# A change to a kernel

A Trainium2 kernel in raw Bass. Each change is traced through the code before it is run; then its result is given, and at the end why.

## The inputs

From the reference program:

~~~python
kernel_name = 'mk_prb_d2_jaxref_r8_49e8df'
~~~

The reference program's inputs, by name, type and shape:

~~~text
L0_attn_x: float32 [16, 256, 128]
L0_attn_Wqkv: float32 [384, 128]
L0_attn_Wout: float32 [128, 128]
L0_ffn_wg: float32 [128, 8]
L0_ffn_W: float32 [8, 128, 128]
L0_ffn_b: float32 [8, 128]
L1_attn_Wqkv: float32 [384, 128]
L1_attn_bqkv: float32 [384]
L1_attn_Wout: float32 [128, 128]
L1_attn_bout: float32 [128]
L1_attn_Wgate: float32 [128, 128]
L1_attn_bgate: float32 [128]
L1_attn_pos_bias: float32 [38, 16]
L1_ffn_gate_w: float32 [128, 8]
L1_ffn_gate_b: float32 [8]
L1_ffn_w1: float32 [8, 128, 512]
L1_ffn_b1: float32 [8, 512]
L1_ffn_w2: float32 [8, 512, 128]
L1_ffn_b2: float32 [8, 128]
L1_ffn_ws1: float32 [128, 512]
L1_ffn_bs1: float32 [512]
L1_ffn_ws2: float32 [512, 128]
L1_ffn_bs2: float32 [128]
~~~

## The kernel

This version passes the check below. Parts that the changes do not touch are left out, as marked.

~~~python
from contextlib import ExitStack
import concourse.bass as bass
from concourse import mybir
F32 = mybir.dt.float32
BF16 = mybir.dt.bfloat16
I32 = mybir.dt.int32
ALU = mybir.AluOpType
ACT = mybir.ActivationFunctionType
AX = mybir.AxisListType
P = 128
B, T, D = 16, 256, 128
H, DK = 16, 8
# ... lines 13 to 20 left out
HROWS = 48
# ... lines 22 to 25 left out
BLK = 64
NB = T // BLK
PAIRS = H // 2
VW = 32
UNITS = 5
VB = 4
TWO_ONES = 1.0019378662109375
PAIR_BLOCKS = ((0, 0), (1, T), (3, 2 * T - BLK))
RANK_BLOCKS = ((3, 0), (2, T), (0, 2 * T - BLK))
TOTAL = 2 * B
OFFSETS = tuple(range(33)) + (48, 64, 96, 128, 192)
MASKED = -1e30
LINE = T + BLK
HID = 512
HC = HID // P
SLOTS = 2 * P
BLOCKS = 2 * B * T // SLOTS + E
EARLY, EARLY1 = 12, 8
FRONT = 1
FIRST_EXPERTS = NS - 3
AT_ONCE = 4
def build(nc, x, wqkv0, wout0, wg0, w_exp0, b_exp0, wqkv1, bqkv1, wout1, bout1, wgate1, bgate1, pos_bias,
          gate_w, gate_b, w1, b1, w2, b2, ws1, bs1, ws2, bs2, out):
    scr_q = nc.dram_tensor("scr_q", (2, P, PAIRS * SC), BF16, kind="Internal").ap()
    scr_k = nc.dram_tensor("scr_k", (2, P, PAIRS * SC), BF16, kind="Internal").ap()
    scr_line = nc.dram_tensor("scr_line", (2, H, LINE), F32, kind="Internal").ap()
    x_slots = nc.dram_tensor("x_slots", (BLOCKS * SLOTS, D), F32, kind="Internal").ap()
    y_slots0 = nc.dram_tensor("y_slots0", (B * T, D), F32, kind="Internal").ap()
    y_slots = nc.dram_tensor("y_slots", (BLOCKS * SLOTS, D), F32, kind="Internal").ap()
    ctx = ExitStack()
    with ctx:
        def sb(name, shape, dt=F32):
            return ctx.enter_context(nc.sbuf_tensor(name, shape, dt))
        def sem(name):
            return ctx.enter_context(nc.semaphore(name))
        X = sb("X", [P, NT, D])
        XN = sb("XN", [P, NT, D])
# ... lines 63 to 68 stand in the diff
        w0T = sb("w0T", [P, E, P])
        bcol = sb("bcol", [P, E * HC + HC + 3])
        bqkg = sb("bqkg", [P, 3])
        bias_f = sb("bias_f", [3, 4, 2, BLK])
        bias_b = sb("bias_b", [3, 2, 2, BLK], BF16)
        bias_v = sb("bias_v", [3, 2, NB, BLK], BF16)
        ones3 = sb("ones3", [3, BLK], BF16)
        bias_g = sb("bias_g", [P, E])
        bdiag1 = sb("bdiag1", [4 * E + 2, ST, D])
        upper = sb("upper", [P, P])
        ones_sq = sb("ones_sq", [P, P])
        rank8 = sb("rank8", [P, E])
# ... lines 81 to 87 stand in the diff
        b0_all = tables[:, 4 * TW - E * D:4 * TW]
        at, block_bufs = 2 * TW, {}
        for name, width in (("x", 2 * D), ("w1", HID), ("w2", HC * D), ("xT", SLOTS), ("y", 2 * D), ("b1", HC)):
            for u in range(2):
                block_bufs[name, u] = tables[:, at:at + width]
                at += width
        picked = tables[:, 0:2 * NT * D].rearrange("p (t k d) -> p t k d", k=2, d=D)
        ws1_sb = sb("ws1_sb", [P, HID])
        ws2_sb = sb("ws2_sb", [P, HC, D])
        pbT = sb("pbT", [H, len(OFFSETS)])
        lines = tables[0:H, 0:2 * LINE].rearrange("h (a c) -> h a c", a=2)
        slot0 = sb("slot0", [P, E])
        steps16 = sb("steps16", [P, B * T // SLOTS])
        numbers = sb("numbers", [P, BLOCKS])
        filled = sb("filled", [P, E])
        totals_last = sb("totals_last", [P, E])
        n_blocks = sb("n_blocks", [P, E])
        ends = [sb(f"ends{i}", [P, E]) for i in range(2)]
        block_e = sb("block_e", [P, BLOCKS])
        block_at = sb("block_at", [P, BLOCKS], I32)
        slots_at = sb("slots_at", [P, 2, NT], I32)
        slot0_of = sb("slot0_of", [P, E])
        token = sb("token", [P, NT])
        kept = sb("kept", [P, NT])
        gate0 = sb("gate0", [P, NT])
        slots0_at = sb("slots0_at", [P, NT], I32)
        slots0_from = sb("slots0_from", [P, NT], I32)
        xstat = sb("xstat", [P, SC])
        wraw = xstat[:].rearrange("p (c n) -> p c n", c=4)
        comb = sb("comb", [P, NT + ST, E])
        comb_s = sb("comb_s", [P, ST, E])
        combT = sb("combT", [4 * E + 2, P])
        acc = [sb(f"acc{i}", [P, ST, D]) for i in range(2)]
        spare = acc[0][:].rearrange("p t d -> p (t d)")
# ... lines 122 to 132 left out
        smax = sb("smax", [P, NB, PAIRS])
        mrest = sb("mrest", [P, NB, PAIRS])
        mparts = sb("mparts", [P, NB, 3, PAIRS], BF16)
        mT = sb("mT", [3 * PAIRS, 2, T], BF16)
# ... lines 137 to 151 left out
        qs = [sb(f"qs{u}", [P, PAIRS, SC], BF16) for u in range(2)]
        ks = [sb(f"ks{u}", [P, PAIRS, SC], BF16) for u in range(2)]
        vals = [sb(f"vals{u}", [P, NB, PAIRS, VW]) for u in range(VB)]
# ... lines 155 to 162 left out
        psS = [ctx.enter_context(nc.psum_tensor(f"psS{i}", [P, 2, 512], F32)) for i in range(2)]
# ... lines 164 to 171 left out
        hi_done, rest_done, mid_done, lo_done = sem("hi_done"), sem("rest_done"), sem("mid_done"), sem("lo_done")
# ... lines 173 to 179 left out
        masks_done, ones_done = sem("masks_done"), sem("ones_done")
        late_in, later_in, wt1_ps, wt1_done = sem("late_in"), sem("later_in"), sem("wt1_ps"), sem("wt1_done")
        lines_done, lines_in = sem("lines_done"), sem("lines_in")
        key_table_in, query_table_in, pos_in = sem("key_table_in"), sem("query_table_in"), sem("pos_in")
        table_step, cap_done, m_in = sem("table_step"), sem("cap_done"), sem("m_in")
# ... lines 185 to 217 left out
        def normal_T(step, start=0, width=SC):
            return XNT[:, step % NS * SC + start:step % NS * SC + start + width]
# ... lines 220 to 223 left out
        x0, x0T, y0 = ([tables[:, 2 * TW + (2 * i + u) * CAP:2 * TW + (2 * i + u + 1) * CAP] for u in range(2)] for i in range(3))
        x_tiles = x.rearrange("b (t p) d -> p (b t) d", p=P)
        @block.sync
        def _(sp):
# ... lines 228 to 240 left out
            late(wraw1[:, 3, :], wout1)
            late(wraw1[:, 4, :], wgate1)
            for i in range(2):
                late(acc[i][:], w_exp0[4 * i:4 * i + 4].rearrange("e f h -> f e h"))
            late(brow[0:E * HC, :], b1.rearrange("e (c p) -> (e c) p", p=P))
            late(brow[E * HC:E * HC + HC, :], bs1.rearrange("(c p) -> c p", p=P))
            for c in range(2):
                sp.dma_start(brow[E * HC + HC + c:E * HC + HC + c + 1, :].rearrange("c (a d n) -> c a d n", a=2, d=DK),
                             bqkv1[c * P:(c + 1) * P].rearrange("(c n a d) -> c a d n", c=1, n=PAIRS, a=2),
                             allow_slow_non_contiguous=True).then_inc(late_in, 16)
            late(brow[E * HC + HC + 2:E * HC + HC + 3, :], bgate1.rearrange("(c p) -> c p", p=P))
            def spread(step):
                for w, scr, n in (("q", scr_q, 0), ("k", scr_k, 1)):
                    for i, (done, count) in enumerate(((hi_done, 2 * step + n + 1), (mid_done, 2 * step + n + 1), (lo_done, 2 * step + n + 1))):
                        sp.wait_ge(done, count)
                        first, copies, stride = PLACES[w][i]
                        for h2 in range(2):
                            sp.dma_start(bass.AP(tensor=scr.tensor,
                                                 offset=scr.offset + (P * (step % 2) + BLK * h2 + DK * first) * PAIRS * SC,
                                                 ap=[[SC, BLK], [DK * stride * PAIRS * SC, copies], [1, SC]]),
                                         bass.AP(tensor=parts[w][:].tensor,
                                                 offset=parts[w][BLK * h2:BLK * (h2 + 1), i, :].offset,
                                                 ap=[[3 * SC, BLK], [0, copies], [1, SC]])).then_inc(scratch_in, 16)
                sp.wait_ge(scratch_in, 192 * (step + 1))
            def load(step):
                if step >= 2:
                    sp.wait_ge(scored, 2 * UNITS * (step - 1))
                for scr, to in ((scr_q, qs), (scr_k, ks)):
                    for h2 in range(2):
                        rows = slice(BLK * h2, BLK * h2 + HROWS)
                        sp.dma_start(to[step % 2][rows].rearrange("r a t -> r (a t)"), scr[step % 2, rows, :]).then_inc(qk_in[step % 2], 16)
            def load_maxima(m):
                sp.wait_ge(negT_done, m + 1)
                n = m + B
# ... lines 275 to 283 stand in the diff
            load(0)
            spread(1)
            load(1)
            x_rows = x.rearrange("b t d -> (b t) d")
            def fill_slots(first, rows):
                sp.dma_start(x_slots[first:first + rows, :].rearrange("(p a) d -> p (a d)", p=P),
                             x_rows[0:rows, :].rearrange("(p a) d -> p (a d)", p=P)).then_inc(spare_in, 16)
            sp.wait_ge(lines_done, 1)
            sp.dma_start(scr_line.rearrange("a h c -> h a c"), lines).then_inc(lines_in, 16)
            sp.wait_ge(consts, 5)
            sp.dma_start(b0_all, b_exp0.rearrange("(a e) d -> a (e d)", a=1).to_broadcast([P, E * D])).then_inc(b0_in, 16)
            for h2 in range(2):
                later(bias_f[:, 0, h2, :].rearrange("a (b d) -> a b d", d=DK),
                      bass.AP(tensor=bqkv1.tensor, offset=bqkv1.offset + 2 * P + DK * h2, ap=[[0, 3], [2 * DK, PAIRS], [1, DK]]))
            later(bias_g[:], gate_b.rearrange("(a n) -> a n", a=1).to_broadcast([P, E]))
            later(wv1[:, P:P + E], gate_w)
            later(ws1_sb[:], ws1)
            later(ws2_sb[:], ws2.rearrange("(c p) n -> p c n", p=P))
            for t in range(ST):
                later(bdiag1[E * t:E * (t + 1), t, :], b2)
                later(bdiag1[4 * E:4 * E + 1, t, :], bs2.rearrange("(a n) -> a n", a=1))
                later(bdiag1[4 * E + 1:4 * E + 2, t, :], bout1.rearrange("(a n) -> a n", a=1))
            def body(s, first, last):
                if s + 2 < NS:
# ... lines 308 to 319 stand in the diff
            load(NS)
            spread(NS + 1)
            load(NS + 1)
            load_maxima(0)
            def body1(s, first, last):
                n = 2 * s
                if s + 2 < 2 * NS:
                    spread(s + 2)
                load_maxima(n + 1 - B)
                if not last:
                    load_maxima(n + 2 - B)
                if s + 2 < 2 * NS:
                    load(s + 2)
                rows = (BLOCKS * SLOTS - B * T) // 2
                if s - NS < 2:
                    fill_slots(B * T + (s - NS) * rows, rows)
            steps(body1, NS)
            def load_block(j, u):
                e = sp.value_load(block_at[0:1, bass.ds(j, 1)], min_val=0, max_val=E - 1)
                if not (isinstance(j, int) and j < 2):
                    sp.wait_ge(hidb_ps, HC * (j - 1))
                sp.dma_start(block_bufs["x", u].rearrange("p (a d) -> p a d", a=2),
                             x_slots[bass.ds(j * SLOTS, SLOTS), :].rearrange("(a p) d -> p a d", p=P)).then_inc(x_in[u], 16)
                sp.dma_start(block_bufs["w1", u], w1[bass.ds(e, 1)].rearrange("a p n -> (a p) n")).then_inc(x_in[u], 16)
            def load_second(j, u):
                e = sp.value_load(block_at[0:1, bass.ds(j, 1)], min_val=0, max_val=E - 1)
                if not (isinstance(j, int) and j < 2):
                    sp.wait_ge(yb_ps, j - 1)
                sp.dma_start(block_bufs["w2", u].rearrange("p (c n) -> p c n", c=HC),
                             w2[bass.ds(e, 1)].rearrange("a (c p) n -> p (a c) n", p=P)).then_inc(w2_in[u], 16)
            def store_block(j, u):
                sp.wait_ge(yb_done, j + 1)
                sp.dma_start(y_slots[bass.ds(j * SLOTS, SLOTS), :].rearrange("(a p) d -> p a d", p=P),
                             block_bufs["y", u].rearrange("p (a d) -> p a d", a=2)).then_inc(y_stored[u], 16)
# ... lines 354 to 380 left out
        def _(pool):
            pool.memset(ident[:], 0.0).then_inc(consts, 1)
# ... lines 383 to 385 left out
            pool.affine_select(out=ident[:], in_=ident[:], compare_op=ALU.not_equal, fill=1.0, base=0,
                               pattern=[[-1, P]], channel_multiplier=1).then_inc(masks_done, 1)
            pool.memset(minus_half[:], -0.5).then_inc(consts, 1)
            pool.affine_select(out=upper[:], in_=ones_sq[:], compare_op=ALU.is_gt, fill=0.0, base=0,
                               pattern=[[1, P]], channel_multiplier=-1).then_inc(masks_done, 1)
            pool.affine_select(out=triangle, in_=cap[:, 0:P], compare_op=ALU.is_ge, fill=0.0, base=0,
                               pattern=[[1, P]], channel_multiplier=-1).then_inc(cap_done, 1)
            pool.wait_ge(masks_done, 2)
            pool.tensor_copy(ident16[:], ident[:]).then_inc(masks_done, 1)
            pool.iota(slot0_of[:], pattern=[[CAP, E]], base=0, channel_multiplier=0, allow_small_or_imprecise_dtypes=True)
            pool.iota(token[:], pattern=[[P, NT]], base=B * T, channel_multiplier=1, allow_small_or_imprecise_dtypes=True)
            pool.iota(steps16[:], pattern=[[SLOTS, B * T // SLOTS]], base=0, channel_multiplier=0,
                      allow_small_or_imprecise_dtypes=True)
            pool.iota(numbers[:], pattern=[[1, BLOCKS]], base=0, channel_multiplier=0, allow_small_or_imprecise_dtypes=True)
            pool.memset(bdiag1[:], 0.0)
            def power(step):
                pool.wait_ge(var_done, step + 1)
                pool.tensor_tensor(rstd0[:], var_eps[:], minus_half[:], ALU.pow).then_inc(pow_done, 1)
            pool.wait_ge(consts, 4)
            power(0)
            pool.wait_ge(xn_done, 1)
            for u in range(VB):
                pool.memset(vals[u][:, :, :, 0:2 * DK], 0.0)
                pool.memset(vals[u][:, :, :, 2 * DK + 2:VW], 0.0)
            for u in range(2):
                last = pool.memset(ks[u][:].rearrange("p a t -> p (a t)").bitcast(F32), TWO_ONES)
            last.then_inc(consts, 1)
            def low(step):
                for n, w in enumerate("qk"):
                    pool.wait_ge(rest_done, 2 * step + n + 1)
                    pool.tensor_copy(parts[w][:, 1, :], rest[w][:]).then_inc(mid_done, 1)
                    pool.wait_ge(mid_done, 2 * step + n + 1)
                    pool.tensor_tensor(parts[w][:, 2, :], rest[w][:], parts[w][:, 1, :], ALU.subtract).then_inc(lo_done, 1)
            low(0)
            power(1)
            low(1)
            for step in range(2, 5):
# ... lines 423 to 438 stand in the diff
                    pool.wait_ge(slots0_done, 1)
                    pool.wait_ge(spare_in, 32)
                for t in range(start, end):
                    pool.indirect_dma_start(x_slots, bass.IndirectOffsetOnAxis(ap=slots0_at[:, t:t + 1], axis=0),
                                            XN[:, t, :], None).then_inc(slots0_in, 16)
            def load_expert(e):
                u = e % 2
                if e >= 2:
                    pool.wait_ge(x0_turned, e - 1)
                pool.dma_start(x0[u].rearrange("p (a d) -> p a d", d=D),
                               x_slots[e * CAP:(e + 1) * CAP, :].rearrange("(a p) d -> p a d", p=P)).then_inc(x0_in[u], 16)
            def store_expert(e):
                u = e % 2
                pool.wait_ge(y0_done, e + 1)
                pool.dma_start(y_slots0[e * CAP:(e + 1) * CAP, :].rearrange("(a p) d -> p a d", p=P),
                               y0[u].rearrange("p (a d) -> p a d", d=D)).then_inc(y0_stored[u], 16)
            def gather0(at):
                if at == 0:
                    for u in range(2):
                        pool.wait_ge(y0_stored[u], 16 * E // 2)
                if at >= 2:
                    pool.wait_ge(streamed, at - 1)
                for t in range(ST):
                    pool.indirect_dma_start(acc[at % 2][:, t, :], None, y_slots0,
                                            bass.IndirectOffsetOnAxis(ap=slots0_from[:, at * ST + t:at * ST + t + 1], axis=0))\
                        .then_inc(yg_in[at % 2], 16)
            def body(s, first, last):
                if s == 0:
                    power(5)
                    low(2)
                    power(6)
                    power(7)
# ... lines 471 to 477 stand in the diff
                    scatter0(8, 16)
                if s == 4:
                    scatter0(16, 24)
                    low(s + 2)
                    scatter0(24, NT)
                    pool.wait_ge(slots0_in, 16 * NT)
                    load_expert(0)
                    load_expert(1)
            steps(body)
            for e in range(2, E):
                load_expert(e)
                store_expert(e - 2)
            store_expert(E - 2)
            store_expert(E - 1)
            gather0(0)
            gather0(1)
            power(NS)
            gather0(2)
            low(NS)
            power(NS + 1)
            gather0(3)
            low(NS + 1)
            power(NS + 2)
            gather0(4)
            def scatter1(start, end):
                if start == 0:
                    pool.wait_ge(xn_done, 2 * NS)
                    pool.wait_ge(spare_in, 64)
                    pool.wait_ge(slots_done, 1)
                for t in range(start, end):
                    for k in range(2):
                        pool.indirect_dma_start(x_slots, bass.IndirectOffsetOnAxis(ap=slots_at[:, k, t:t + 1], axis=0),
                                                XN[:, t, :], None).then_inc(slots_in, 16)
# ... lines 511 to 533 left out
        def _(dve):
# ... lines 535 to 560 left out
            def split(step):
                for n, (w, ps) in enumerate((("q", psA), ("k", psB))):
                    dve.wait_ge(hi_done, 2 * step + n + 1)
                    if layer[0]:
                        dve.scalar_tensor_tensor(out=rest[w][:], in0=ps[:], scalar=bqkg[:, n:n + 1], in1=parts[w][:, 0, :],
                                                 op0=ALU.add, op1=ALU.subtract).then_inc(rest_done, 1)
                    else:
                        dve.tensor_tensor(rest[w][:], ps[:], parts[w][:, 0, :], ALU.subtract).then_inc(rest_done, 1)
            def clip(n, i):
                dve.wait_ge(exp_done, UNITS * n + i + 1)
                if i == 4:
                    to = probs[i].rearrange("p (a c) -> p a c", a=8)
                    top = bass.AP(tensor=cap[:].tensor, offset=cap[:].offset, ap=[[2 * T, P], [0, 8], [1, P]])
                else:
                    to = probs[i].rearrange("p (a c) -> p a c", a=2)
                    top = bass.AP(tensor=cap[:].tensor, offset=cap[:].offset, ap=[[2 * T, P], [0, 2], [1, 2 * T]])
                dve.scalar_tensor_tensor(out=to, in0=to, scalar=CLIP_LO, in1=top, op0=ALU.max, op1=ALU.min).then_inc(clipped, 1)
            def finish(u, n):
                dve.wait_ge(weighed, 3 * n + 3)
                dve.transpose(heads_T[:].rearrange("p a q r -> p (a q r)"), psN[u][:]).then_inc(heads_turned, 1)
                dve.wait_ge(heads_turned, n + 1)
                dve.reciprocal(rden[:], heads_T[:, :, :, 2 * DK:2 * DK + 2].rearrange("p a q h -> p q a h")).then_inc(rden_done, 1)
                dve.wait_ge(rden_done, n + 1)
                for a in range(2):
                    dve.tensor_tensor(divided[:, :, a], heads_T[:, a, :, 0:2 * DK].rearrange("p q (h d) -> p q h d", d=DK),
                                      bass.AP(tensor=rden[:].tensor, offset=rden[:, :, a, :].offset,
                                              ap=[[T // 8, P], [4, T // 32], [1, 2], [0, DK]]), ALU.mult).then_inc(divided_done, 1)
                dve.wait_ge(divided_done, 2 * n + 2)
                turned = divided[:].rearrange("p q a h d -> p (q a h d)")
                if layer[0]:
                    dve.transpose(ungated, turned).then_inc(ungated_done, 1)
                    dve.wait_ge(ungated_done, n + 1 - B)
                    dve.wait_ge(eg_out, n // 2 - NS + 1)
                    dve.wait_ge(out_ps, n)
                    dve.scalar_tensor_tensor(out=heads[:], in0=eg[n // 2 % 3][:, u * T:(u + 1) * T], scalar=1.0, in1=ungated,
                                             op0=ALU.add, op1=ALU.mult).then_inc(heads_done, 1)
                else:
                    if n:
                        dve.wait_ge(out_ps, n)
                    dve.transpose(heads[:], turned).then_inc(heads_done, 1)
            def add_out(n):
                dve.wait_ge(out_ps, n + 1)
                ps = psB if n % 2 else psA
                dst = X[:, 2 * (n % B):2 * (n % B) + 2, :]
                dve.tensor_tensor(dst, dst, ps[:, 0:2 * D].rearrange("p (t d) -> p t d", t=2), ALU.add).then_inc(x_done, 1)
            dve.wait_ge(x_first, 16)
            moments_of(0)
            normalise(0)
            for u in range(VB):
                for h2 in range(2):
# ... lines 611 to 616 stand in the diff
            dve.memset(combT[4 * E:4 * E + 2, :], 1.0)
            dve.memset(comb[:, NT:, :], 0.0)
            dve.memset(lines, MASKED).then_inc(lined, 1)
            dve.wait_ge(lined, 1)
            dve.wait_ge(pos_in, 16)
            run = 33
            here, back = BLK - 1, T - 1
            dve.tensor_copy(lines[:, 1, here:here + run], pbT[:, 0:run])
            dve.tensor_copy(lines[:, 0, back - run + 1:back + 1],
                            bass.AP(tensor=pbT[:].tensor, offset=pbT[:].offset + run - 1, ap=[[len(OFFSETS), H], [-1, run]]))
            for n in range(run, len(OFFSETS)):
                dve.tensor_copy(lines[:, 1, here + OFFSETS[n]:here + OFFSETS[n] + 1], pbT[:, n:n + 1])
                last = dve.tensor_copy(lines[:, 0, back - OFFSETS[n]:back - OFFSETS[n] + 1], pbT[:, n:n + 1])
            last.then_inc(lines_done, 1)
            split(0)
            dve.wait_ge(x_rest, 16)
            moments_of(1)
            normalise(1)
            split(1)
            dve.wait_ge(x_last, 16)
            for step in range(2, 5):
                moments_of(step)
                normalise(step)
            dve.wait_ge(cap_done, 1)
            for h2 in range(2):
                rows = slice(BLK * h2, BLK * (h2 + 1))
                for _, at in PAIR_BLOCKS:
                    last = dve.tensor_copy(cap[rows, at:at + BLK], triangle[rows, rows])
            last.then_inc(cap_done, 1)
            dve.wait_ge(cap_done, 2)
            count = [0]
            def link(instruction):
                count[0] += 1
# ... lines 650 to 672 left out
            def choose0():
# ... lines 674 to 677 left out
                link(dve.tensor_tensor(rt[1], logit0[:], wide3(rs[0]), ALU.subtract))
# ... lines 679 to 716 left out
            def split_bias():
# ... lines 718 to 720 left out
                dve.tensor_tensor(bias_f[:, 1], bias_f[:, 0], bias_b[:, 0], ALU.subtract).then_inc(bias_step, 1)
# ... lines 722 to 724 left out
                dve.tensor_tensor(bias_f[:, 2], bias_f[:, 1], bias_b[:, 1], ALU.subtract).then_inc(bias_step, 1)
                dve.tensor_scalar(bias_f[:, 3], bias_b[:, 0], ident[0:3, 0:1], None, ALU.mult).then_inc(bias_step, 1)
                dve.wait_ge(bias_step, 5)
                dve.scalar_tensor_tensor(out=bias_f[:, 0], in0=bias_b[:, 1], scalar=ident[0:3, 1:2], in1=bias_f[:, 3],
                                         op0=ALU.mult, op1=ALU.add).then_inc(bias_step, 1)
                dve.wait_ge(bias_step, 6)
                dve.scalar_tensor_tensor(out=bias_f[:, 3], in0=bias_f[:, 2], scalar=ident[0:3, 2:3], in1=bias_f[:, 0],
                                         op0=ALU.mult, op1=ALU.add).then_inc(bias_step, 1)
                dve.wait_ge(bias_step, 7)
                dve.tensor_copy(bias_v[:], bass.AP(tensor=bias_f[:].tensor, offset=bias_f[:, 3].offset,
                                                   ap=[[8 * BLK, 3], [BLK, 2], [0, NB], [1, BLK]])).then_inc(ones_done, 1)
# ... lines 736 to 792 left out
            def add_bias(n, i):
                dve.wait_ge(scored, UNITS * n + i + 1)
                dve.wait_ge(weighed, weighed_by(n - 1, i))
                if i == 4:
                    to = probs[i].rearrange("p (h g c) -> p h g c", h=2, g=4)
                    ps = psS[1][:].rearrange("p h (g c) -> p h g c", g=4)
                    table = key_table[:, :, 0:P].rearrange("p (g h) c -> p h g c", h=2)
                    last = [dve.tensor_tensor(to[:, h], ps[:, h], table[:, h], ALU.add) for h in range(2)][-1]
                else:
                    to = probs[i].rearrange("p (w c) -> p w c", w=2)
                    for b, at in PAIR_BLOCKS:
                        width = T - BLK * b
                        p0 = pair_of(i, 0)
                        last = dve.tensor_tensor(to[:, :, at:at + width], psS[1][:, :, at:at + width],
                                                 key_table[:, p0:p0 + 3:2, 0:width], ALU.add)
                last.then_inc(biased, 1)
            def maxima(m, i):
                for w in range(2):
                    dve.wait_ge(ranked, 2 * (UNITS * m + i) + w + 1)
                    dve.tensor_reduce(out=granules[:, 16 * i + 8 * w:16 * i + 8 * (w + 1)],
                                      in_=psS[0][:, w, :].rearrange("p (g c) -> p g c", c=BLK), axis=AX.X, op=ALU.max).then_inc(maxed, 1)
            def negate(m):
# ... lines 815 to 829 left out
                dve.scalar_tensor_tensor(out=mrest[:], in0=smax[:], scalar=-1.0, in1=mparts[:, :, 0, :], op0=ALU.mult,
                                         op1=ALU.subtract).then_inc(neg_step, 1)
# ... lines 832 to 834 left out
                dve.tensor_tensor(mparts[:, :, 2, :], mrest[:], mparts[:, :, 1, :], ALU.subtract).then_inc(neg_done, 1)
# ... lines 836 to 847 left out
            dve.wait_ge(table_step, 1)
# ... lines 849 to 859 left out
            def choose_both():
                link(dve.tensor_tensor(rt[1], rt[0], rt[2], ALU.add))
                assert count[0] == BOTH_AT
                link(dve.tensor_tensor(rs[1][:], rs[1][:], rs[0][:], ALU.subtract))
# ... lines 864 to 880 left out
            def slots1():
                link(dve.tensor_tensor(slot0[:], ends[0][:], n_blocks[:], ALU.subtract))
                link(dve.tensor_scalar(slot0[:], slot0[:], float(SLOTS), None, ALU.mult))
                link(dve.tensor_tensor(rt[3], rt[3], spread_over(slot0, [[E, P], [0, NT], [1, E]]), ALU.add))
                for k, (onehot, at) in enumerate(((rt[0], rs[0]), (rt[2], rs[3]))):
# ... lines 886 to 998 left out
            def combine(s, pair, u):
# ... lines 1000 to 1002 left out
                for k in range(2):
                    for t in range(ST):
# ... lines 1005 to 1008 left out
                        done = dve.scalar_tensor_tensor(out=acc[u][:, t, :],
# ... lines 1010 to 1012 left out
                    done.then_inc(summed if k else first_added, 1)
# ... lines 1014 to 1028 left out
        def _(act):
            act.wait_ge(wt_ps, 1)
            for c in range(2):
                act.activation(wT0[:, c, :].rearrange("p (a d n) -> p n a d", a=2, d=DK),
                               psA[:, c * P:(c + 1) * P].rearrange("p (n a d) -> p n a d", n=PAIRS, a=2), ACT.Copy)
# ... lines 1034 to 1036 left out
            act.activation(wv0[:, 0:P].rearrange("p (a n d) -> p a n d", a=2, n=PAIRS),
                           wT0[:, 2, :].rearrange("p (n a d) -> p a n d", a=2, n=PAIRS), ACT.Copy).then_inc(wt_done, 1)
# ... lines 1039 to 1060 left out
            def values_out(step):
                for u, ps in enumerate((psB, psA) if layer[0] else (psA, psB)):
# ... lines 1063 to 1068 left out
                    for h2 in range(2):
                        rows = slice(BLK * h2, BLK * (h2 + 1))
                        at = vals[n % VB][rows, :, :, DK * h2:DK * (h2 + 1)]
                        last = act.activation(at, ps[rows, 0:T].rearrange("p (b a d) -> p b a d", b=NB, d=DK), ACT.Copy)
# ... lines 1073 to 1081 left out
            def exps(n, i):
# ... lines 1083 to 1085 left out
                act.activation(probs[i].rearrange("p (a c) -> p a c", a=2), psS[(UNITS * n + i) % 2][:], ACT.Exp,
# ... lines 1087 to 1104 left out
            for c in range(2):
                act.activation(wT1[:, c, :].rearrange("p (a d n) -> p n a d", a=2, d=DK),
                               psA[:, c * P:(c + 1) * P].rearrange("p (n a d) -> p n a d", n=PAIRS, a=2), ACT.Copy,
# ... lines 1108 to 1110 left out
            act.activation(wv1[:, 0:P].rearrange("p (a n d) -> p a n d", a=2, n=PAIRS),
                           psA[:, 2 * P:3 * P].rearrange("p (n a d) -> p a n d", a=2, n=PAIRS), ACT.Copy).then_inc(wt1_done, 1)
# ... lines 1113 to 1171 left out
            def maxima_out(m):
# ... lines 1173 to 1176 left out
                act.activation(mT[:].rearrange("r h (b i) -> r h b i", b=NB),
                               ps[0:3 * PAIRS, :].rearrange("r (b h i) -> r h b i", b=NB, h=2), ACT.Copy).then_inc(negT_done, 1)
# ... lines 1179 to 1225 left out
            def shared(s):
                if not (isinstance(s, int) and s == 0):
                    act.wait_ge(y_ps, s)
                for c in range(HC):
                    act.wait_ge(hid_ps, HC * s + c + 1)
                    act.activation(wide[2][:, c * SC:(c + 1) * SC], psS[c // 2][:, c % 2, :], ACT.Gelu,
# ... lines 1232 to 1234 left out
            def blocks(j, u):
# ... lines 1236 to 1238 left out
                for c in range(HC):
                    act.wait_ge(hidb_ps, HC * j + 2 * (c // 2) + 2)
                    act.activation(wide[u][:, c * SLOTS:(c + 1) * SLOTS], psS[u][:, c // 2, c % 2 * SLOTS:(c % 2 + 1) * SLOTS],
# ... lines 1242 to 1251 left out
        def _(pe):
            pe.wait_ge(masks_done, 1)
            pe.wait_ge(w_in, 48)
            for c in range(4):
                last = pe.transpose(psA[:, c * P:(c + 1) * P], wraw[:, c, :], ident[:])
            last.then_inc(wt_ps, 1)
            def turn(step):
                pe.wait_ge(xn_done, step + 1)
                for t in range(ST):
                    last = pe.transpose(psA[:, t * P:(t + 1) * P], normal_tile(step, t), ident[:])
# ... lines 1262 to 1267 left out
            def value_product(step, u, ps, wv, biased_too):
                for h2 in range(2):
                    rows = slice(BLK * h2, BLK * (h2 + 1))
                    if biased_too:
                        pe.matmul(ps[rows, 0:T], ones3[:], bias_v[:, h2].rearrange("a b d -> a (b d)"), start=True, stop=False,
                                  skip_group_check=True)
                for b in range(NB):
                    for h2 in range(2):
                        at = u * T + b * BLK
                        last = pe.matmul(ps[BLK * h2:BLK * (h2 + 1), b * BLK:(b + 1) * BLK], normal_T(step, at, BLK),
                                         wv[:, h2 * BLK:(h2 + 1) * BLK], start=(b == 0 and not biased_too), stop=True,
                                         skip_group_check=True)
                last.then_inc(v_ps, 1)
            def logits(wv):
                for t in range(NT):
                    last = pe.matmul(psA[:, E * t:E * (t + 1)], XNT[:, t * P:(t + 1) * P], wv[:, P:P + E], start=(t == 0), stop=True,
                                     skip_group_check=True)
# ... lines 1285 to 1293 left out
            def score_unit(n, i, ps, rows, done):
                qb, kb, t0 = qs[n // 2 % 2], ks[n // 2 % 2], n % 2 * T
                cells = []
                if i < 4:
                    for b, at in PAIR_BLOCKS:
                        cells += [(w, pair_of(i, w), b, at) for w in range(2)]
                else:
                    cells += [(p % 2, p, 2, p // 2 * P) for p in range(PAIRS)]
                begun = set()
                for w, p, b, at in cells:
                    width = T - BLK * b
                    for h2 in range(2):
                        r = BLK * h2
                        last = pe.matmul(ps[r:r + BLK, w, at:at + width], kb[r:r + rows, p, t0 + BLK * b:t0 + BLK * (b + 1)],
                                         qb[r:r + rows, p, t0 + BLK * b:t0 + T], start=(w not in begun), stop=True, skip_group_check=True)
                    begun.add(w)
                if done is not None:
                    last.then_inc(done, 1)
            def score(n, i):
# ... lines 1313 to 1317 left out
                score_unit(n, i, psS[c % 2], HROWS, scored)
            def weigh(n, k):
# ... lines 1320 to 1328 left out
                if k < 2:
                    cells = [(b, at, k, [(k + 2 * g, 2 * k + g // 2, g % 2) for g in range(4)]) for b, at in PAIR_BLOCKS]
                else:
                    cells = [(2, None, j, [(2 * g + j, 4, j) for g in range(4)]) for j in range(2)]
                for b, at, a, group in cells:
                    width = T - BLK * b
                    to = a * T + BLK * b
                    for g, (p, i, w) in enumerate(group):
                        from_ = w * 2 * T + (p // 2 * P if at is None else at)
                        last = pe.matmul(psN[u][VW * g:VW * (g + 1), to:to + width], vals[n % VB][:, b, p, :],
                                         probs[i][:, from_:from_ + width], start=(k == 0 and b == 0), stop=(k == 2),
                                         skip_group_check=True)
# ... lines 1341 to 1363 left out
            for e in range(4):
                last = pe.transpose(psA[:, e * P:(e + 1) * P], acc[0][:, e, :], ident[:])
            last.then_inc(wt1_ps, 1)
            pe.wait_ge(rest_done, 4)
            for e in range(4):
                last = pe.transpose(psB[:, e * P:(e + 1) * P], acc[1][:, e, :], ident[:])
            last.then_inc(wt1_ps, 1)
            pe.wait_ge(wt1_done, 1)
            for c in range(4):
                last = pe.transpose(psA[:, c * P:(c + 1) * P], wraw1[:, c, :], ident[:])
            last.then_inc(wt1_ps, 1)
            pe.wait_ge(wt1_done, 2)
            pe.transpose(psB[:, 0:P], wraw1[:, 4, :], ident[:])
            nb = E * HC + HC + 3
            pe.transpose(psB[:, P:P + nb], brow, ident[0:nb, 0:nb]).then_inc(wt1_ps, 1)
            pe.wait_ge(wt1_done, WT1)
            pe.wait_ge(ones_done, 1)
            pe.wait_ge(masks_done, 3)
# ... lines 1382 to 1385 left out
            def turn_expert(e):
                ps = psA if e % 4 < 2 else psB
                pe.wait_ge(x0_in[e % 2], 16 * (e // 2 + 1))
                for t in range(ST):
                    last = pe.transpose(ps[:, t * P:(t + 1) * P], x0[e % 2][:, t * D:(t + 1) * D], ident[:])
# ... lines 1391 to 1463 left out
                    values_read(n + 4)
                if s < 2:
                    turn(2 * s + 5)
                if s == 2:
                    pe.wait_ge(routing, ONEHOT_AT)
                    count_tokens(rt[0])
                if experts:
                    pe.wait_ge(x_done, n)
                    turn_expert(e + 2)
                score(n + 1, 4)
                if s < 2:
                    pe.wait_ge(xnT_done, 2 * s + 6)
                out_project(0, n)
                if experts:
                    pe.wait_ge(heads_done, n + 1)
                    expert(e + 2)
                    turn_expert(e + 3)
            steps(body)
            weigh(B - 1, 1)
            weigh(B - 1, 2)
            layer[0] = 1
            def score1(n, i):
                c = UNITS * n + i
                if i == 0:
                    pe.wait_ge(m_in, 32 * (n - B + 1))
                if c == UNITS * B:
                    pe.wait_ge(exp_done, c)
                else:
                    pe.wait_ge(biased, c - UNITS * B)
                score_unit(n, i, psS[1], HROWS + 3, scored)
            def rank(m, i):
                n = m + B
                if i == 0:
# ... lines 1497 to 1503 stand in the diff
                    if unit >= 2:
                        pe.wait_ge(maxed, unit - 1)
                    if i < 4:
                        cells = [(pair_of(i, w), b, at) for b, at in RANK_BLOCKS]
                    else:
                        cells = [(p, 1, p // 2 * P) for p in range(w, PAIRS, 2)]
                    for c, (p, b, at) in enumerate(cells):
                        width = BLK * (b + 1)
                        for h2 in range(2):
# ... lines 1513 to 1527 stand in the diff
                n = m + B
                if m:
                    pe.wait_ge(negT_done, m)
                ps = psB if m % 2 == 0 else psA
                values_read(min(n + 2 + n % 2, TOTAL))
                pe.wait_ge(x_done, n - 2)
                for b in range(NB):
                    last = pe.matmul(ps[0:3 * PAIRS, b * P:(b + 1) * P], mparts[:, b].rearrange("p k a -> p (k a)"), ident16[:],
                                     start=True, stop=True)
                last.then_inc(negT_ps, 1)
            def turn_weights(n):
                pe.wait_ge(comb_s_done, n + 1)
                pe.transpose(psA[0:4 * E, 0:P], comb_s[:].rearrange("p t e -> p (t e)"), ident[:]).then_inc(combT_ps, 1)
            def bias_product(n):
                pe.wait_ge(combT_done, n + 1)
                pe.matmul(psA[:], combT[:], bdiag1[:].rearrange("k t d -> k (t d)"), start=True, stop=True).then_inc(bias_ps, 1)
            def gate(step):
                pe.matmul(psA[:], wT1[:, 4, :], normal_T(step), start=True, stop=True).then_inc(gate_ps, 1)
            def values1(step):
                for u, ps in ((0, psB), (1, psA)):
                    if u == 0:
                        pe.wait_ge(rest_done, 2 * min(step + (step > NS), 2 * NS - 1) + 2)
                    else:
                        pe.wait_ge(rest_done, 2 * min(step + (step > NS), 2 * NS - 1) + 1)
                    value_product(step, u, ps, wv1, True)
            pe.wait_ge(wt1_done, WT1)
            pe.wait_ge(later_in, 16 * LATER)
            pe.wait_ge(ones_done, 2)
            pe.wait_ge(x_done, B - 1)
            turn(NS)
            pe.wait_ge(xnT_done, NS + 1)
            gate(NS)
            pe.wait_ge(eg_out, 1)
# ... lines 1561 to 1654 left out
            def shared(s):
                if not (isinstance(s, int) and s == 0):
                    pe.wait_ge(gelu_done, HC * s)
                for c in range(HC):
                    pe.matmul(psS[c // 2][:, c % 2, :], ws1_sb[:, c * P:(c + 1) * P], XNT[:, bass.ds(s * SC, SC)], start=True, stop=True).then_inc(hid_ps, 1)
# ... lines 1660 to 1670 left out
            def turn_block(j, u, pair):
                pe.wait_ge(x_in[u], 32 * (pair + 1))
                ps = psB if u else psA
                for t in range(2):
                    last = pe.transpose(ps[:, t * P:(t + 1) * P], block_bufs["x", u][:, t * D:(t + 1) * D], ident[:])
                last.then_inc(xb_turned, 1)
            def hidden(j, u):
                pe.wait_ge(xb_done, j + 1)
                for c in range(HC):
                    pe.matmul(psS[u][:, c // 2, c % 2 * SLOTS:(c % 2 + 1) * SLOTS], block_bufs["w1", u][:, c * P:(c + 1) * P],
# ... lines 1681 to 1733 left out
~~~

## The check

Each version is built for the chip and then run in the instruction-level simulator with its race detector on. The run must end, and the outputs must be finite and agree with the reference within bounds. A version can fail by a data race, a semaphore race, a deadlock, NaN or inf, wrong values, a read of memory that it has not written, or a refusal by the build. The simulator fills memory that was never written with NaN and refuses most reads of bytes that still belong to an earlier tile. The race detector takes semaphore waits and drains, with what follows from them, as order. Queue order serves between TensorE's matmuls and transposes, except in the row-tile case below; on another engine it does not order a compute instruction's write after an earlier compute instruction's read, whatever the distance. It also counts as data races, when nothing orders them, two engines on one PSUM bank and 32-partition quadrant, reads included; two matmuls from different row tiles of one tiling mode into one bank and quadrant; and two Pool instructions in which different Q7 cores both read or both write the same 16 partitions, the cores being counted from each operand's start partition. A wait on an engine's compute instruction covers its earlier compute instructions. Most reads of SBUF or PSUM bytes last written under another tensor's name are refused, padding included.

## Change 1, to the kernel above

~~~diff
--- before.py
+++ after.py
@@ -63,6 +63,7 @@
         logit0 = sb("logit0", [P, NT, E])
         ident = sb("ident", [P, P])
         ident16 = sb("ident16", [P, P], BF16)
+        two_ident = sb("two_ident", [P, BLK], BF16)
         cap = sb("cap", [P, 2 * T])
         wT1 = sb("wT1", [P, 5, P])
         wv1 = sb("wv1", [P, P + E])
@@ -81,7 +82,7 @@
         TW = PAIRS * T
         tables = sb("tables", [P, 4 * TW])
         key_table = tables[:, 0:TW].rearrange("p (a c) -> p a c", a=PAIRS)
-        query_parts = tables[:, TW:2 * TW].bitcast(BF16).rearrange("p (k a c) -> p k a c", k=2, a=PAIRS)
+        query_parts = tables[:, TW:2 * TW].bitcast(BF16).rearrange("p (h a c) -> p h a c", h=2, a=PAIRS)
         turned_key = tables[:, TW:2 * TW].rearrange("p (a c) -> p a c", a=PAIRS)
         turned_query = tables[:, 2 * TW:3 * TW].rearrange("p (a c) -> p a c", a=PAIRS)
         triangle = tables[:, 3 * TW:3 * TW + P]
@@ -275,9 +276,9 @@
                 for h2 in range(2):
                     at = BLK * h2 + HROWS
                     sp.dma_start(qs[n // 2 % 2][at:at + 3, :, n % 2 * T:(n % 2 + 1) * T], mT[:, h2, :]).then_inc(m_in, 16)
-            def load_table(to, a, done):
-                for h2 in range(2):
-                    sp.dma_start(to[BLK * h2:BLK * (h2 + 1)],
+            def load_table(to, a, heads_at, done):
+                for u, h2 in enumerate(heads_at):
+                    sp.dma_start(to[BLK * u:BLK * (u + 1)],
                                  bass.AP(tensor=scr_line.tensor, offset=scr_line.offset + (a * H + h2) * LINE,
                                          ap=[[1, BLK], [2 * LINE, PAIRS], [1, T]])).then_inc(done, 16)
             spread(0)
@@ -308,12 +309,15 @@
                     spread(s + 2)
                 if s == 0:
                     sp.wait_ge(lines_in, 16)
-                    load_table(turned_key, 0, key_table_in)
-                    load_table(turned_query, 1, query_table_in)
+                    load_table(turned_key, 0, (0, 1), key_table_in)
+                    load_table(turned_query, 1, (0, 0), query_table_in)
                 if s + 2 < NS:
                     load(s + 2)
                 if s < 2:
                     fill_slots(s * B * T // 2, B * T // 2)
+                if s == 1:
+                    sp.wait_ge(table_step, 4)
+                    load_table(turned_query, 1, (1, 1), query_table_in)
             steps(body)
             layer[0] = 1
             spread(NS)
@@ -423,16 +427,18 @@
                 power(step)
             def backward(t):
                 return bass.AP(tensor=t.tensor, offset=t.offset + T - 1, ap=[t.ap[0], [T, PAIRS], [-1, T]])
-            def split_tables():
+            def split_key_table():
                 pool.wait_ge(key_table_in, 32)
                 pool.tensor_copy(key_table, backward(turned_key)).then_inc(table_step, 1)
-                pool.wait_ge(query_table_in, 32)
-                pool.wait_ge(table_step, 1)
-                pool.tensor_copy(query_parts[:, 0], backward(turned_query)).then_inc(table_step, 1)
-                pool.wait_ge(table_step, 2)
-                pool.tensor_tensor(turned_query, turned_query, backward(query_parts[:, 0]), ALU.subtract).then_inc(table_step, 1)
-                pool.wait_ge(table_step, 3)
-                pool.tensor_copy(query_parts[:, 1], backward(turned_query)).then_inc(table_step, 1)
+            def split_query_table(h2):
+                pool.wait_ge(query_table_in, 32 * (h2 + 1))
+                pool.wait_ge(table_step, 3 * h2 + 1)
+                pool.tensor_copy(query_parts[:, h2], backward(turned_query)).then_inc(table_step, 1)
+                pool.wait_ge(table_step, 3 * h2 + 2)
+                pool.tensor_tensor(turned_query, turned_query, backward(query_parts[:, h2]), ALU.subtract).then_inc(table_step, 1)
+                pool.wait_ge(table_step, 3 * h2 + 3)
+                pool.tensor_copy(query_parts[BLK:P, h2], backward(turned_query[BLK:P])).then_inc(table_step, 1)
+                pool.wait_ge(table_step, 3 * h2 + 4)
             def scatter0(start, end):
                 if start == 0:
                     pool.wait_ge(xn_done, NS)
@@ -471,7 +477,10 @@
                 elif s + 2 < NS and s not in (3, 4):
                     low(s + 2)
                 if s == 1:
-                    split_tables()
+                    split_key_table()
+                    split_query_table(0)
+                if s == 2:
+                    split_query_table(1)
                 if s == 3:
                     scatter0(0, 8)
                     low(s + 2)
@@ -611,6 +620,10 @@
                     rows = slice(BLK * h2, BLK * (h2 + 1))
                     for h in range(2):
                         dve.memset(vals[u][rows, :, :, 2 * DK + h:2 * DK + h + 1], float(h == h2))
+            dve.wait_ge(masks_done, 1)
+            for h2 in range(2):
+                rows = slice(BLK * h2, BLK * (h2 + 1))
+                dve.tensor_copy(two_ident[rows, :], ident[rows, rows])
             dve.memset(ones3[:], 1.0).then_inc(ones_done, 1)
             for e in range(E):
                 last = dve.memset(rank8[:, e:e + 1], float(E - e))
@@ -1497,7 +1510,7 @@
                     pe.wait_ge(qk_in[n // 2 % 2], 64 * (n // 4 + 1))
                 if m == 0 and i == 0:
                     pe.wait_ge(exp_done, UNITS * B)
-                    pe.wait_ge(table_step, 4)
+                    pe.wait_ge(table_step, 7)
                 qb, kb, t0 = qs[n // 2 % 2], ks[n // 2 % 2], n % 2 * T
                 for w in range(2):
                     unit = 2 * (UNITS * m + i) + w
@@ -1513,15 +1526,16 @@
                             r = BLK * h2
                             pe.matmul(psS[0][r:r + BLK, w, at:at + width], qb[r:r + HROWS, p, t0 + BLK * b:t0 + BLK * (b + 1)],
                                       kb[r:r + HROWS, p, t0:t0 + width], start=(c == 0), stop=True, skip_group_check=True)
-                    for k in range(2):
-                        if i < 4:
-                            for p, b, at in cells:
-                                width = BLK * (b + 1)
-                                last = pe.matmul(psS[0][:, w, at:at + width], ident16[:], query_parts[:, k, p, T - width:T], start=False,
-                                                 stop=True, skip_group_check=True)
-                        else:
-                            last = pe.matmul(psS[0][:, w, :], ident16[:], query_parts[:, k, w:PAIRS:2, P:T], start=False, stop=True,
-                                             skip_group_check=True)
+                    if i < 4:
+                        for p, b, at in cells:
+                            width = BLK * (b + 1)
+                            for h2 in range(2):
+                                last = pe.matmul(psS[0][BLK * h2:BLK * (h2 + 1), w, at:at + width], two_ident[:],
+                                                 query_parts[:, h2, p, T - width:T], start=False, stop=True, skip_group_check=True)
+                    else:
+                        for h2 in range(2):
+                            last = pe.matmul(psS[0][BLK * h2:BLK * (h2 + 1), w, :], two_ident[:],
+                                             query_parts[:, h2, w:PAIRS:2, P:T], start=False, stop=True, skip_group_check=True)
                     last.then_inc(ranked, 1)
             def turn_maxima(m):
                 pe.wait_ge(neg_done, m + 1)
~~~

### Trace

1. Hunks in order.
- `two_ident` [P, 64] BF16 is added, 128 bytes per partition.
- `query_parts` keeps its bytes; its first inner index changes from part k to head h2.
- `load_table` takes `heads_at`, naming the head loaded into each partition half.
- SP `body`: the key loads use (0, 1) and the query loads (0, 0). At s == 1 it adds a wait for `table_step` 4 and a second query load with (1, 1).
- Pool: `split_tables` becomes `split_key_table` plus `split_query_table(h2)`, with a half-partition copy.
- Pool `body`: the splits run at s == 1 and s == 2.
- DVE: it waits for `masks_done` 1, then makes two copies into `two_ident`.
- PE `rank`: the wait becomes `table_step` 7, and the bias matmuls use `two_ident` with 64-row outputs.

2. `two_ident`: the growth is 128 bytes, and the full total cannot be formed from the printed lines. The bytes are written by `dve.tensor_copy(two_ident[rows, :], ident[rows, rows])` for rows 0:64 and 64:128. Each source is a diagonal 64x64 block of `ident`, so both halves are identities, and input and output start on the same partition. All 128 rows and 64 columns are covered.

3. Is `ident` complete when DVE reads it? The affine_select on `ident` carries the first `masks_done` increment. The later ones come from the same Pool stream, so a count of 1 implies the `ident` write. Could the new wait block for ever? DVE has already run `normalise(0)`. Pool's `power(0)` comes after the mask instructions, and nothing printed in Pool before `power(0)` waits on this part of DVE. No cycle is visible.

4. Does PE read `two_ident` after both copies? The next DVE instruction is `dve.memset(ones3[:], 1.0).then_inc(ones_done, 1)`. PE waits for `ones_done` 1 and later 2, well before `rank`. A wait on that instruction covers the earlier copies on DVE.

5. Loaded bytes: for (0, 0), u=0 writes partitions 0..63 and u=1 writes 64..127. Both read from `scr_line.offset + (H + 0) * LINE`, with row step 1. Partition r and partition 64+r therefore hold the same row r of head 0 in each pair. The (1, 1) load does the same for head 1. The key load with (0, 1) reproduces the old one.

6. `table_step` by hand: the key copy gives 1. For h2=0, the wait is 1, the high copy gives 2, the subtract after wait 2 gives 3, and the half copy after wait 3 gives 4; then Pool waits for 4. For h2=1, the waits are 4, 5, 6 and 7, and the increments reach 5, 6 and 7. PE's wait for 7 matches the final count. The printed `dve.wait_ge(table_step, 1)` still names the key copy.

7. `turned_key` shares its bytes with all of `query_parts`. Could a head's write destroy the key before it is copied? Writing `query_parts[:, 0]` waits for `table_step` 1, and head 1 follows it. That closes the alias.

8. Contents: after the high copy, all 128 partitions of `query_parts[:, h2]` hold bf16 high parts, reversed. The subtraction reads that plane through `backward` and leaves residuals in `turned_query` in its own order. The last copy replaces only partitions 64..127 with the reversed residual. Partitions 0..63 stay high and 64..127 become low. The h2=1 plane starts TW bf16 elements later, and the two planes fill exactly TW floats. `turned_query[BLK:P]` keeps row step and column step and starts at partition 64, so `backward` stays inside each row.

9. The half copy starts at partition 64, so its Q7 cores count from there: core 0 takes partitions 64..79, which core 4 takes in a full copy. Could that collide with neighbouring Pool instructions? Before it stands the wait for `3 * h2 + 3`, and after it the wait for `3 * h2 + 4`. As the Trainium skill's GPSIMD page states, consecutive Pool instructions are no barrier between cores, and a wait on the producer's completion is what is required. Both sides have one. The neighbours in the following `low` are issued only after the trailing wait.

10. Second query load: does it overwrite residuals still being read? SP waits for `table_step` 4, the completion of the last h2=0 read of `turned_query`. The subtraction's write is covered too. `query_table_in` stands at 32 until then. The two new DMAs take it to 64, which is exactly what `split_query_table(1)` awaits before its first copy. The first threshold of 32 cannot be met by a second-round increment, because the second round is issued only after the first wait passed.

11. Deadlock between SP and Pool: at s=0 SP issues both first loads, then `load(2)`. At s=1 SP does `spread(3)`, `load(3)` (scored 20) and `fill_slots`, and then waits for 4. Pool at s=1 does `low(3)`, which `spread(3)` needs, then the splits, which need only the s=0 loads. At s=2 Pool runs `low(4)` before waiting for 64. SP issued the head-1 loads before `spread(4)`, and `spread(4)` gets its parts from that `low(4)`. For s=3 onward nothing new is awaited. The printed edges form no cycle.

12. `turned_query` now lives until s=2, and its floats 2*TW..3*TW are shared with `x0` and `x0T`. Pool issues `load_expert(0)` at s=4, after its own wait for 7, so that DMA follows the last read. `load_expert(1)` follows it there, and `x0T` is written only after `x0_in`. `triangle` and `b0_all` start at 3*TW and beyond. The definition of `rt` is left out, so its location cannot be checked; no printed line puts it in this range.

13. Rank matmul shapes: `two_ident[:]` is K=128, M=64, and the moving operand is 128 partitions of up to 512 bf16 columns. The output is 64 partitions starting at 0 or 64, within one bank w. For i < 4 the cells are 0:256, 256:448 and 448:512, with widths 256, 192 and 64. For i = 4, four heads of 128 columns give 512. Output row r becomes high[r] + low[64+r] for head h2, matching the qb/kb product written to rows 64*h2. This is the former sum of two parts, merged into one contraction.

14. Accumulation bits: the c=0 products for both h2 use start=True and clear their own quadrants in bank w. The remaining products fill the rest of the 512 columns. Each new matmul has start=False and lands on columns whose bits are set, so it adds. The skill's PSUM page makes clearing per bank and quadrant, so the halves do not disturb each other. Each column is added to once per h2.

15. Row tiles: the qb/kb products use 48 rows, hence 64-row tiles at rows 0 and 64. The new ones use the full 128 rows with 64-column tiles. Does the h2=1 output pair different row tiles of one mode? The products into partitions 64..127 come only from row tile 64 of the 64x64 mode, and the new ones belong to a 128x64 mode with a single row tile. They are not different row tiles of one mode, so TensorE queue order serves. `last` is the h2=1 matmul, and matmuls complete in program order, so `ranked` covers both halves and DVE's `maxima` is not early.

16. Weighing: counts, halves, aliases and accumulation all agree. The riskiest new access is SP's head-1 load into `turned_query`, closed by `sp.wait_ge(table_step, 4)`. Next is the half-partition Pool copy, closed by its two surrounding waits. Left-out aliases and total SBUF space remain the residual risk. The forecast is that the version passes.

Verdict before the run: it passes the check (chance of passing: 88 in 100).

### Result

The version passed the check. It also gave the right result on a Trainium2 chip.

## Why change 1 passed

A near version failed with a data race:

~~~text
RaceCondition: Serialization hazard (Pool instruction with Q7 core 0 reading SBUF partitions 64-79 then Pool instruction with Q7 core 4 reading SBUF partitions 64-79): the earlier instruction is Pool instruction #56 and engine Pool is only synchronized with Pool instructions through #55 when the current instruction issues; two Q7 cores both reading, or both writing, the same 16 SBUF partitions at the same time can corrupt data and hang the Pool engine (seen on trn2 hardware). Make the Pool engine wait for the earlier instruction's completion before it issues the current one.
Earlier instruction:
[cut]
~~~

From that version to this one:

~~~diff
--- before.py
+++ after.py
@@ -439,4 +439,5 @@
                 pool.wait_ge(table_step, 3 * h2 + 3)
                 pool.tensor_copy(query_parts[BLK:P, h2], backward(turned_query[BLK:P])).then_inc(table_step, 1)
+                pool.wait_ge(table_step, 3 * h2 + 4)
             def scatter0(start, end):
                 if start == 0:
~~~

The place most easily broken is the new half copy, `pool.tensor_copy(query_parts[BLK:P, h2], backward(turned_query[BLK:P]))`. Its operands start at partition 64, so Q7 core 0 handles partitions 64-79. Pool instructions that start at partition 0 handle those partitions with core 4. The message states the rule: two cores both reading, or both writing, the same 16 partitions need a completion wait between the instructions. The GPSIMD page agrees that consecutive Pool instructions are no barrier between cores.

Before the copy, `pool.wait_ge(table_step, 3 * h2 + 3)` orders the full-width subtraction. After it, `pool.wait_ge(table_step, 3 * h2 + 4)` holds whatever Pool issues next.

The near version lacks only that last wait. Its message names Pool instruction #56, with core 0 reading 64-79, followed by core 4 reading 64-79, and Pool synchronized only through #55. #56 is likely the h2=0 half copy and the later one likely the first `tensor_copy` in `low(4)` at s == 2. `low(4)` runs before `split_query_table(1)`, whose own wait for 4 therefore comes too late.

The reloaded `turned_query` is kept by `sp.wait_ge(table_step, 4)`, and PE waits for the final count of 7.

The trace in hindsight. The forecast was right. Step 9 decided it: it counted core 0 from partition 64, named core 4 as the other user, required waits on both sides, and pointed to the following `low`, which the near version's message bears out. The build and run settle the SBUF space doubt of step 16 and the left-out location of `rt` in step 12, as far as the check reaches. The chip result separately shows right values in the run made. Steps 3 and 11 spoke only of printed edges when they ruled out a deadlock; the completed run settles that for this version.

To carry over. When a change adds a Pool compute instruction whose operands start at a nonzero partition, count the Q7 cores from that start and check for a completion wait both before it and before the next Pool instruction on the same partitions, even one in another helper with unrelated buffers.
